# A change to a kernel

A Trainium2 kernel in Tile for eight cores. Each change is traced through the code before it is run; then its result is given, and at the end why.

## The inputs

From the reference program:

~~~python
kernel_name = 'mk_seq_postln_d1_jaxref_r4_9f0d09'
~~~

The reference program's inputs, by name, type and shape, before any split over the cores:

~~~text
L0_attn_query: bfloat16 [16, 512, 256]
L0_attn_wq: bfloat16 [256, 256]
L0_attn_wk: bfloat16 [256, 256]
L0_attn_wv: bfloat16 [256, 256]
L0_attn_wo: bfloat16 [256, 256]
L0_attn_Aq: bfloat16 [256, 8]
L0_attn_Bq: bfloat16 [8, 256]
L0_attn_Av: bfloat16 [256, 8]
L0_attn_Bv: bfloat16 [8, 256]
L0_ffn_W_exp: bfloat16 [256, 1024]
L0_ffn_b_exp: bfloat16 [1024]
L0_ffn_up_weights: bfloat16 [10, 512, 2, 2]
L0_ffn_up_bias: bfloat16 [1024]
L0_ffn_down_weights: bfloat16 [10, 512, 2, 2]
L0_ffn_W_con: bfloat16 [1024, 256]
L0_ffn_b_con: bfloat16 [256]
L0_ffn_down_bias: bfloat16 [256]
~~~

## The kernel

This version passes the check below.

~~~python
import math
import numpy as np
import ml_dtypes
from concourse import mybir
import concourse.bass as bass
from concourse import replica_groups as rg
from concourse.libnrt import PhysicalAddress
A = mybir.ActivationFunctionType
O = mybir.AluOpType
X = mybir.AxisListType.X
BF = mybir.dt.bfloat16
F32 = mybir.dt.float32
POOL = mybir.EngineType.Pool
SP = mybir.EngineType.SP
NB, T, D, H, DH, DHID = 2, 512, 256, 16, 16, 1024
EPS = 1e-5
bf16 = ml_dtypes.bfloat16
def input_shard_spec():
    return {"L0_attn_query": (("core_a", "core_b", "hbm"), None, None)}
def _target(arm, r):
    want = arm.logical - arm.logical % 8 + r
    return PhysicalAddress.from_phys(rg.logical_to_physical_core_id(want))
def _rope_tables():
    pos = np.arange(T, dtype=np.float32)
    i = np.arange(0, DH, 2, dtype=np.float32) / DH
    th = pos[:, None] / (np.float32(10000.0) ** i[None, :])
    sin, cos = np.sin(th).T, np.cos(th).T
    cos16 = np.repeat(cos, 2, axis=0)
    sin16 = np.repeat(sin, 2, axis=0)
    sin16[0::2] *= -1.0
    q = np.concatenate([cos16, sin16], 0)
    q = np.tile(q, (4, 1))
    return (
        q.astype(np.float32),
        np.tile(cos16, (8, 1)).astype(np.float32),
        np.tile(sin16, (8, 1)).astype(np.float32),
    )
def _sel_tables():
    fwd = np.zeros((16, 5, 2, 32), np.float32)
    bwd = np.zeros((16, 5, 2, 32), np.float32)
    for m in range(5):
        for x in range(32):
            fwd[x >> (m + 1), m, (x >> m) & 1, x] = 1.0
            bwd[x & ((1 << m) - 1), m, (x >> m) & 1, x] = 1.0
    return np.concatenate([fwd.reshape(16, -1), bwd.reshape(16, -1)], 1).astype(bf16)
def kernel(tc, ins, outs):
    nc = tc.nc
    import contextlib
    with contextlib.ExitStack() as st:
        _body(tc, nc, st, ins, outs[0])
def _body(tc, nc, st, ins, out):
    v, s, g, pe, sy = nc.vector, nc.scalar, nc.gpsimd, nc.tensor, nc.sync
    cst = st.enter_context(tc.sbuf_pool(name="cst", bufs=1))
    wk2 = st.enter_context(tc.sbuf_pool(name="wk2", bufs=2))
    wk4 = st.enter_context(tc.sbuf_pool(name="wk4", bufs=4))
    psc = st.enter_context(tc.psum_pool(name="psc", bufs=2))
    psg = st.enter_context(tc.psum_pool(name="psg", bufs=2))
    ppv = st.enter_context(tc.psum_pool(name="ppv", bufs=2))
    x = ins["L0_attn_query"]
    st.enter_context(nc.allow_non_contiguous_dma("small strided loads"))
    st.enter_context(nc.allow_low_precision("bf16 matmul operands"))
    xt = cst.tile([128, 8, D], BF, name="xt")
    xv = x.rearrange("b (j p) d -> p (b j) d", p=128)
    ident = cst.tile([128, 128], BF, name="ident")
    idd = nc.inline_tensor(np.eye(128).astype(bf16), name="c_ident")
    qtab, kcos, ksin = _rope_tables()
    d_qt = nc.inline_tensor(qtab, name="c_qtab")
    d_kc = nc.inline_tensor(kcos, name="c_kcos")
    d_ks = nc.inline_tensor(ksin, name="c_ksin")
    d_sel = nc.inline_tensor(_sel_tables(), name="c_sel")
    def wload(eng, key, name):
        t = cst.tile([128, 2, D], BF, name=name)
        eng.dma_start(out=t[:], in_=ins[key].rearrange("(k p) n -> p k n", p=128))
        return t
    sy.dma_start(out=ident[:], in_=idd[:, :])
    sy.dma_start(out=xt[:, 0:4, :], in_=xv[:, 0:4, :])
    wq = wload(s, "L0_attn_wq", "wq")
    aqv = cst.tile([128, 2, 2, 8], BF, name="aqv")
    bqv = cst.tile([8, 2, D], BF, name="bqv")
    for n, (a, b) in enumerate((("L0_attn_Aq", "L0_attn_Bq"), ("L0_attn_Av", "L0_attn_Bv"))):
        s.dma_start(out=aqv[:, n], in_=ins[a].rearrange("(k p) r -> p k r", p=128))
        s.dma_start(out=bqv[:, n], in_=ins[b][:, :])
    wkk = wload(s, "L0_attn_wk", "wkk")
    tq = cst.tile([128, T], F32, name="tq")
    sy.dma_start(out=tq[:], in_=d_qt[:, :])
    tkc = cst.tile([128, T], F32, name="tkc")
    tks = cst.tile([128, T], F32, name="tks")
    sy.dma_start(out=tkc[:], in_=d_kc[:, :])
    s.dma_start(out=tks[:], in_=d_ks[:, :])
    wv = wload(sy, "L0_attn_wv", "wv")
    wo = wload(sy, "L0_attn_wo", "wo")
    sy.dma_start(out=xt[:, 4:8, :], in_=xv[:, 4:8, :])
    wexp = cst.tile([128, 2, DHID], BF, name="wexp")
    sy.dma_start(out=wexp[:], in_=ins["L0_ffn_W_exp"].rearrange("(k p) n -> p k n", p=128))
    sel = cst.tile([16, 2, 5, 2, 32], BF, name="sel")
    sy.dma_start(out=sel[:].rearrange("p a b c d -> p (a b c d)"), in_=d_sel[:, :])
    wcon = cst.tile([128, 8, D], BF, name="wcon")
    wcv = ins["L0_ffn_W_con"].rearrange("(hi g l) d -> l hi g d", hi=32, g=8, l=4)
    for l in range(4):
        sy.dma_start(out=wcon[32 * l : 32 * l + 32], in_=wcv[l])
    bdat = [cst.tile([16, 31 * 128], BF, name=f"bdat{q}") for q in range(4)]
    def dslot(q, m):
        n = (1 << m) if q < 2 else (1 << (4 - m))
        order = range(5) if q < 2 else range(4, -1, -1)
        off = 0
        for mm in order:
            if mm == m:
                break
            off += (1 << mm) if q < 2 else (1 << (4 - mm))
        rows = (1 << (4 - m)) if q < 2 else (1 << m)
        return bdat[q][0:rows, off * 128 : (off + n) * 128].rearrange(
            "p (j b o i) -> p j b o i", j=n, b=32, o=2, i=2
        )
    uw, dw = ins["L0_ffn_up_weights"], ins["L0_ffn_down_weights"]
    for q in range(4):
        w = uw if q < 2 else dw
        for m in range(5):
            dst = dslot(q, m)
            if q % 2 == 1:
                src = w[5 + m].rearrange("(n j b) o i -> n j b o i", n=1 << (4 - m), j=1 << m, b=32)
            else:
                src = w[m].rearrange("(b n j) o i -> n j b o i", b=32, n=1 << (4 - m), j=1 << m)
            if q < 2:
                if q == 0:
                    for j in range(1 << m):
                        sy.dma_start(out=dst[:, j], in_=src[:, j])
                else:
                    sy.dma_start(out=dst.rearrange("p j b o i -> p (j b o i)"), in_=src.rearrange("n j b o i -> n (j b o i)"))
            else:
                srcp = src.rearrange("n j b o i -> j n b o i")
                if q == 2:
                    for j in range(1 << (4 - m)):
                        sy.dma_start(out=dst[:, j], in_=srcp[:, j])
                else:
                    sy.dma_start(
                        out=dst.rearrange("p j b o i -> p j (b o i)"), in_=srcp.rearrange("j n b o i -> j n (b o i)")
                    )
    bexp = cst.tile([128, 8], BF, name="bexp")
    sy.dma_start(out=bexp[:], in_=ins["L0_ffn_b_exp"].rearrange("(t p) -> p t", p=128))
    upb = cst.tile([1, DHID], BF, name="upb")
    sy.dma_start(out=upb[:], in_=ins["L0_ffn_up_bias"].rearrange("(a n) -> a n", a=1))
    obias = cst.tile([2, D], BF, name="obias")
    sy.dma_start(out=obias[0:1, :], in_=ins["L0_ffn_b_con"].rearrange("(a n) -> a n", a=1))
    sy.dma_start(out=obias[1:2, :], in_=ins["L0_ffn_down_bias"].rearrange("(a n) -> a n", a=1))
    ipad = cst.tile([128, 2, D], BF, name="ipad")
    g.memset(ipad[:], 0.0)
    onesr = cst.tile([2, 128], BF, name="onesr")
    g.memset(onesr[:], 1.0)
    neghalf = cst.tile([128, 1], F32, name="neghalf")
    g.memset(neghalf[:], -0.5)
    va = cst.tile([128, 8, H, DH + 1], BF, name="va")
    g.memset(va[:].rearrange("p a h e -> p (a h e)"), 1.0)
    for k in range(2):
        g.tensor_copy(ipad[:, k, 128 * k : 128 * k + 128], ident[:])
    bd = []
    for q in range(4):
        t = cst.tile([128, 8, 128], BF, name=f"bd{q}")
        g.memset(t[:].rearrange("p a b -> p (a b)"), 0.0)
        bd.append(t)
    pA = psg.tile([128, 1024], BF, name="pg")
    for n in range(2):
        for k in range(2):
            pe.transpose(pA[0:8, (2 * n + k) * 128 : (2 * n + k) * 128 + 128], aqv[:, n, k, :], ident[:])
    aT = cst.tile([8, 2, D], BF, name="aT")
    v.tensor_scalar(aT[:].rearrange("p a b -> p (a b)"), pA[0:8, 0:512], 4.0, None, O.mult)
    wqA = cst.tile([128, 2, H, 2, DH], BF, name="wqA")
    pW = psg.tile([128, 2, D], F32, name="pg")
    for k in range(2):
        pe.matmul(pW[:, k, :], aT[:, 0, 128 * k : 128 * k + 128], bqv[:, 0, :], start=True, stop=True)
    v.tensor_tensor(
        wqA[:, :, :, 0, :], pW[:].rearrange("p k (h d) -> p k h d", h=H), wq[:].rearrange("p k (h d) -> p k h d", h=H), O.add
    )
    def swap(eng, dst, src):
        for a in range(2):
            eng.tensor_copy(dst[a], src[1 - a])
    for k in range(2):
        sv = wqA[:, k, :, 0, :].rearrange("p h (i two) -> p h i two", two=2)
        dv = wqA[:, k, :, 1, :].rearrange("p h (i two) -> p h i two", two=2)
        swap(g, [dv[:, :, :, 0], dv[:, :, :, 1]], [sv[:, :, :, 0], sv[:, :, :, 1]])
    wkJ = cst.tile([128, 2, D], BF, name="wkJ")
    sv = wkk[:].rearrange("p k (n two) -> p (k n) two", two=2)
    dv = wkJ[:].rearrange("p k (n two) -> p (k n) two", two=2)
    swap(v, [dv[:, :, 0], dv[:, :, 1]], [sv[:, :, 0], sv[:, :, 1]])
    wve = cst.tile([128, 2, D], BF, name="wve")
    pW2 = psg.tile([128, 2, D], F32, name="pg")
    for k in range(2):
        pe.matmul(pW2[:, k, :], aT[:, 1, 128 * k : 128 * k + 128], bqv[:, 1, :], start=True, stop=True)
    v.tensor_tensor(wve[:], pW2[:], wv[:], O.add)
    xT = [cst.tile([128, 2, T], BF, name=f"xT{b}") for b in range(NB)]
    qT = [cst.tile([128, 4, T], BF, name=f"qT{b}") for b in range(NB)]
    kT = [cst.tile([128, 4, T], BF, name=f"kT{b}") for b in range(NB)]
    kd = [cst.tile([128, 2, T], BF, name=f"kd{b}") for b in range(NB)]
    def proj(b):
        px = psg.tile([128, 2, T], BF, name="pg")
        for i in range(4):
            for k in range(2):
                pe.transpose(px[:, k, 128 * i : 128 * i + 128], xt[:, 4 * b + i, 128 * k : 128 * k + 128], ident[:])
        v.tensor_copy(xT[b][:, 0], px[:, 0])
        s.copy(xT[b][:, 1], px[:, 1])
        for ht in range(2):
            pk = psg.tile([128, T], F32, name="pg")
            for k in range(2):
                pe.matmul(pk[:], wkk[:, k, 128 * ht : 128 * ht + 128], xT[b][:, k, :], start=k == 0, stop=k == 1)
            pj = psg.tile([128, T], F32, name="pg")
            for k in range(2):
                pe.matmul(pj[:], wkJ[:, k, 128 * ht : 128 * ht + 128], xT[b][:, k, :], start=k == 0, stop=k == 1)
            t1 = wk2.tile([128, T], BF, name="t1")
            t2 = wk2.tile([128, T], BF, name="t2")
            v.tensor_tensor(t1[:], pk[:], tkc[:], O.mult)
            v.tensor_tensor(t2[:], pj[:], tks[:], O.mult)
            v.tensor_tensor(kd[b][:, ht, :], t1[:], t2[:], O.add)
            for hh in range(8):
                h = 8 * ht + hh
                for c in range(2):
                    p0 = 32 * (h % 4) + 16 * c
                    sy.dma_start(out=kT[b][p0 : p0 + 16, h // 4, :], in_=kd[b][16 * hh : 16 * hh + 16, ht, :])
        for t4 in range(4):
            pq = psg.tile([128, T], F32, name="pg")
            for k in range(2):
                pe.matmul(
                    pq[:],
                    wqA[:, k, 4 * t4 : 4 * t4 + 4].rearrange("p h c d -> p (h c d)"),
                    xT[b][:, k, :],
                    start=k == 0,
                    stop=k == 1,
                )
            v.tensor_tensor(qT[b][:, t4, :], pq[:], tq[:], O.mult)
        for ip in range(2):
            pv_ = psg.tile([128, 2, D], F32, name="pg")
            for e in range(2):
                i = 2 * ip + e
                for k in range(2):
                    pe.matmul(pv_[:, e, :], xT[b][:, k, 128 * i : 128 * i + 128], wve[:, k, :], start=k == 0, stop=k == 1)
            v.tensor_copy(
                va[:, 4 * b + 2 * ip : 4 * b + 2 * ip + 2, :, 0:DH], pv_[:].rearrange("p e (h d) -> p e h d", h=H)
            )
    den = cst.tile([128, 8, H], F32, name="den")
    x1T = [cst.tile([128, 2, T], BF, name=f"x1T{b}") for b in range(NB)]
    def layernorm(ps, dst):
        stt = wk4.tile([128, 6], F32, name="stt")
        v.bn_stats(stt[:], ps)
        mv = wk4.tile([128, 2], F32, name="mv")
        v.bn_aggr(mv[:], stt[:])
        ve = wk4.tile([128, 1], F32, name="ve")
        g.tensor_scalar(ve[:], mv[:, 1:2], EPS, None, O.add)
        rs = wk4.tile([128, 1], F32, name="rs")
        g.tensor_tensor(rs[:], ve[:], neghalf[:], O.pow)
        v.tensor_scalar(dst, ps, mv[:, 0:1], rs[:], O.subtract, O.mult)
    def attn_tile(b, i):
        tt = 4 * b + i
        w = 128 * (i + 1)
        pvt = ppv.tile([128, H, DH + 1], F32, name="pv")
        nt4 = {0: 4, 1: 2, 2: 1, 3: 1}[i]
        for u in range(2 * 4 // nt4):
            rg0, t0 = 2 * (u % 2), nt4 * (u // 2)
            sc = psc.tile([128, 2, 512], F32, name="sc")
            for n in range(nt4):
                for j in range(i + 1):
                    for e in range(2):
                        r = 32 * (rg0 + e)
                        pe.matmul(
                            sc[:, e, n * w + 128 * j : n * w + 128 * j + 128],
                            kT[b][r : r + 32, t0 + n, 128 * j : 128 * j + 128],
                            qT[b][r : r + 32, t0 + n, 128 * i : 128 * i + 128],
                            start=True,
                            stop=True,
                            tile_position=(r, 0),
                        )
            pt = wk4.tile([128, 2, nt4, i + 1, 128], BF, name=f"pt{i}", tag="pt")
            s.activation(
                pt[:].rearrange("p e n j q -> p e (n j q)"), sc[:, :, 0 : nt4 * w], A.Exp, scale=0.25
            )
            dg = pt[:, :, :, i, :]
            g.affine_select(dg, dg, [[0, 2], [0, nt4], [1, 128]], O.is_ge, 0.0, base=0, channel_multiplier=-1)
            for n in range(nt4):
                for e in range(2):
                    h = 4 * (t0 + n) + rg0 + e
                    for j in range(i + 1):
                        pe.matmul(pvt[:, h, :], pt[:, e, n, j, :], va[:, 4 * b + j, h, :], start=j == 0, stop=j == i)
        v.tensor_copy(den[:, tt, :], pvt[:, :, DH])
        rec = wk2.tile([128, H], F32, name="rec")
        v.reciprocal(rec[:], den[:, tt, :])
        at = wk2.tile([128, H, DH], BF, name="at")
        v.tensor_tensor(at[:], pvt[:, :, 0:DH], rec[:].unsqueeze(2).to_broadcast([128, H, DH]), O.mult)
        pT = psg.tile([128, 2, 128], BF, name="pg")
        for k in range(2):
            pe.transpose(pT[:, k, :], at[:].rearrange("p h d -> p (h d)")[:, 128 * k : 128 * k + 128], ident[:])
        aTt = wk2.tile([128, 2, 128], BF, name="aTt")
        v.tensor_copy(aTt[:], pT[:])
        po = psg.tile([128, D], F32, name="pg")
        for k in range(2):
            pe.matmul(po[:], aTt[:, k, :], wo[:, k, :], start=k == 0, stop=False)
        for k in range(2):
            pe.matmul(po[:], xT[b][:, k, 128 * i : 128 * i + 128], ipad[:, k, :], start=False, stop=k == 1)
        x1 = wk2.tile([128, D], BF, name="x1")
        layernorm(po[:], x1[:])
        pT2 = psg.tile([128, 2, 128], BF, name="pg")
        for k in range(2):
            pe.transpose(pT2[:, k, :], x1[:, 128 * k : 128 * k + 128], ident[:])
        v.tensor_copy(x1T[b][:, :, 128 * i : 128 * i + 128], pT2[:])
    W1 = cst.tile([128, 2, DHID], BF, name="W1")
    W2 = cst.tile([128, 8, D], BF, name="W2")
    b1 = cst.tile([128, 8], F32, name="b1")
    def fold():
        pb = cst.tile([128, 32, 32], BF, name="pb")
        prev = {}
        for step in range(5):
            n = 1 << step
            pf = psc.tile([128, 2, 512], F32, name="sc")
            for q in range(4):
                m = step if q < 2 else 4 - step
                rows = 16 >> step
                rows = (1 << (4 - m)) if q < 2 else (1 << m)
                dat = dslot(q, m)
                for half in range((n + 7) // 8):
                    j0, j1 = 8 * half, min(8 * half + 8, n)
                    for z in range(2):
                        src = dat[:, j0:j1, :, :, z] if q < 2 else dat[:, j0:j1, :, z, :]
                        pe.matmul(
                            pf[32 * q : 32 * q + 32, half, 0 : (j1 - j0) * 64].rearrange(
                                "p (j b z) -> p j b z", j=j1 - j0, b=32
                            ),
                            sel[0:rows, q // 2, m, z, :],
                            src,
                            start=z == 0,
                            stop=z == 1,
                            tile_position=(0, 32 * q),
                        )
            pfv = pf[:].rearrange("p e n -> p (e n)")[:, 0 : n * 64].rearrange("p (j b z) -> p j b z", j=n, b=32)
            cur = cst.tile([128, 32, 2 * n], F32, name=f"prod{step}") if step < 4 else pb
            for d in range(2):
                ps_ = slice(64 * d, 64 * d + 64)
                if step == 0:
                    v.tensor_copy(cur[ps_], pfv[ps_, 0])
                    continue
                for z in range(2):
                    if d == 0:
                        o = cur[ps_, :, z * n : z * n + n]
                    else:
                        o = cur[ps_].rearrange("p b (j z) -> p b j z", z=2)[:, :, :, z]
                    v.tensor_tensor(o, prev[0][ps_], pfv[ps_, :, :, z].rearrange("p j b -> p b j"), O.mult)
            prev[0] = cur
        for q in range(4):
            for l in range(4):
                sy.dma_start(
                    out=bd[q][32 * l : 32 * l + 32, :, 32 * l : 32 * l + 32],
                    in_=pb[32 * q : 32 * q + 32].rearrange("p (t l) c -> p l t c", l=4)[:, l],
                )
        weT = cst.tile([128, 8, D + 1], BF, name="weT", tag="f0")
        v.tensor_copy(weT[:, :, D], bexp[:])
        for t2 in range(2):
            pt_ = psg.tile([128, 4, D], BF, name="pg")
            for t in range(4):
                for k in range(2):
                    pe.transpose(
                        pt_[:, t, 128 * k : 128 * k + 128], wexp[:, k, 128 * (4 * t2 + t) : 128 * (4 * t2 + t) + 128], ident[:]
                    )
            v.tensor_copy(weT[:, 4 * t2 : 4 * t2 + 4, 0:D], pt_[:])
        yT = cst.tile([128, 8, D + 1], BF, name="yT", tag="f1")
        for t in range(8):
            py = psg.tile([128, D + 1], F32, name="pg")
            pe.matmul(py[:], bd[0][:, t, :], weT[:, t, :], start=True, stop=True)
            v.tensor_copy(yT[:, t, :], py[:])
        yP = cst.tile([128, 8, D + 1], BF, name="yP", tag="f2")
        for a in range(4):
            for l in range(4):
                for g8 in range(8):
                    sy.dma_start(
                        out=yP[32 * l + a : 32 * l + 32 : 4, g8, :] if False else yP[bass.ds(32 * l + a, 8, 4), g8, :],
                        in_=yT[32 * a + 4 * g8 + l : 32 * a + 4 * g8 + l + 1, :, :],
                    )
        for dh in range(2):
            W1v = W1[:, dh, :].rearrange("p (hi g l) -> p g l hi", hi=32, g=8)
            for g2 in range(2):
                pw = psg.tile([128, 4, 128], F32, name="pg")
                for gg in range(4):
                    pe.matmul(
                        pw[:, gg, :], yP[:, 4 * g2 + gg, 128 * dh : 128 * dh + 128], bd[1][:, 4 * g2 + gg, :], start=True, stop=True
                    )
                v.tensor_copy(W1v[:, 4 * g2 : 4 * g2 + 4], pw[:].rearrange("p g (l hi) -> p g l hi", l=4))
        b1r = cst.tile([1, DHID], BF, name="b1r")
        b1v = b1r[:].rearrange("p (hi g l) -> p g l hi", hi=32, g=8)
        for g2 in range(2):
            pw = psg.tile([128, 4, 128], F32, name="pg")
            for gg in range(4):
                pe.matmul(pw[0:1, gg, :], yP[:, 4 * g2 + gg, D : D + 1], bd[1][:, 4 * g2 + gg, :], start=True, stop=True)
            v.tensor_copy(b1v[:, 4 * g2 : 4 * g2 + 4], pw[0:1].rearrange("p g (l hi) -> p g l hi", l=4))
        pb1 = psg.tile([128, 8], F32, name="pg")
        for t in range(8):
            pe.matmul(pb1[:, t : t + 1], b1r[:, 128 * t : 128 * t + 128], onesr[0:1, 0:1], start=True, stop=False)
            pe.matmul(pb1[:, t : t + 1], upb[:, 128 * t : 128 * t + 128], onesr[0:1, 0:1], start=False, stop=True)
        v.tensor_copy(b1[:], pb1[:])
        z_ = cst.tile([128, 8, D], BF, name="z_", tag="f0")
        for g8 in range(8):
            pz = psg.tile([128, D], F32, name="pg")
            pe.matmul(pz[:], bd[3][:, g8, :], wcon[:, g8, :], start=True, stop=True)
            v.tensor_copy(z_[:, g8, :], pz[:])
        zP = cst.tile([128, 8, D], BF, name="zP", tag="f1")
        for a in range(4):
            for l in range(4):
                for g8 in range(8):
                    sy.dma_start(
                        out=zP[32 * a + 4 * g8 + l : 32 * a + 4 * g8 + l + 1, :, :],
                        in_=z_[bass.ds(32 * l + a, 8, 4), g8, :],
                    )
        for t in range(8):
            pw = psg.tile([128, D], F32, name="pg")
            pe.matmul(pw[:], bd[2][:, t, :], zP[:, t, :], start=True, stop=True)
            v.tensor_copy(W2[:, t, :], pw[:])
    oall = cst.tile([128, 8, D], BF, name="oall")
    recv = cst.tile([128, 8, 8, D], BF, name="recv")
    def ffn(b, i0, i1):
        n = 128 * (i1 - i0)
        gT = wk2.tile([128, 8, T], BF, name="gT")
        for ht in range(8):
            ph = psg.tile([128, T], F32, name="pg")
            for k in range(2):
                pe.matmul(
                    ph[:, 0:n], W1[:, k, 128 * ht : 128 * ht + 128], x1T[b][:, k, 128 * i0 : 128 * i1], start=k == 0, stop=k == 1
                )
            s.activation(gT[:, ht, 0:n], ph[:, 0:n], A.Gelu, bias=b1[:, ht : ht + 1])
        for i in range(i0, i1):
            py = psg.tile([128, D], F32, name="pg")
            q = 128 * (i - i0)
            for ht in range(8):
                pe.matmul(py[:], gT[:, ht, q : q + 128], W2[:, ht, :], start=ht == 0, stop=False)
            for k in range(2):
                pe.matmul(py[:], x1T[b][:, k, 128 * i : 128 * i + 128], ipad[:, k, :], start=False, stop=False)
            pe.matmul(py[:], onesr[:], obias[:], start=False, stop=True)
            layernorm(py[:], oall[:, 4 * b + i, :])
    pid = sy.partition_id()
    def send(cc, h, t0, t1):
        for arm in tc.SwitchCoreId([POOL], n=128):
            me = arm.logical % 8
            pa = _target(arm, 0)
            if me != 0:
                mask = rg.get_dma_mask_from_physical(arm.pa.phys, pa.phys)
                cc.remote_dma(
                    recv[:, me, t0:t1, :],
                    oall[:, t0:t1, :],
                    remote_sem=cc.sems[h],
                    pid=pa.pnc,
                    routing_id=pa.rid,
                    dma_engine_mask=mask,
                )
            else:
                if h == 0:
                    cc.wait_entry_barrier(synchronizes=[recv[:]])
                cc.wait_inc(cc.sems[h], 3 * 16 + 4 * 8, acquire=[recv[:, :, t0:t1, :]])
        ov = out.rearrange("(r b) (j p) d -> r p (b j) d", r=8, p=128)
        with tc.If(pid == 0):
            for r in range(8):
                src = oall[:, t0:t1, :] if r == 0 else recv[:, r, t0:t1, :]
                sy.dma_start(out=ov[r][:, t0:t1, :], in_=src)
    g.memset(recv[:, :, 0, 0:1], 0.0)
    proj(0)
    for i in range(4):
        attn_tile(0, i)
    proj(1)
    fold()
    for i in range(4):
        attn_tile(1, i)
    with tc.collective(replica_groups=[list(range(8))], shared_outs=[recv[:]], sems=2) as cc:
        ffn(0, 0, 4)
        send(cc, 0, 0, 4)
        ffn(1, 0, 4)
        send(cc, 1, 4, 8)
~~~

## The check

Each version is built for the chip and then run in the instruction-level simulator with its race detector on. The run must end, and the outputs must be finite and agree with the reference within bounds. A version can fail by a data race, a semaphore race, a deadlock, NaN or inf, wrong values, a read of memory that it has not written, or a refusal by the build. The simulator fills memory that was never written with NaN and refuses most reads of bytes that still belong to an earlier tile. Tile gives a tile its slot at its first write; tiles of one tag take their slots in the order in which the code first writes them, while other ready work may be reordered; a deadlock over slots is found when the kernel is built.

## Change 1, to the kernel above

~~~diff
--- before.py
+++ after.py
@@ -28,21 +28,16 @@
     cos16 = np.repeat(cos, 2, axis=0)
     sin16 = np.repeat(sin, 2, axis=0)
     sin16[0::2] *= -1.0
-    q = np.concatenate([cos16, sin16], 0)
-    q = np.tile(q, (4, 1))
-    return (
-        q.astype(np.float32),
-        np.tile(cos16, (8, 1)).astype(np.float32),
-        np.tile(sin16, (8, 1)).astype(np.float32),
-    )
-def _sel_tables():
-    fwd = np.zeros((16, 5, 2, 32), np.float32)
-    bwd = np.zeros((16, 5, 2, 32), np.float32)
-    for m in range(5):
-        for x in range(32):
-            fwd[x >> (m + 1), m, (x >> m) & 1, x] = 1.0
-            bwd[x & ((1 << m) - 1), m, (x >> m) & 1, x] = 1.0
-    return np.concatenate([fwd.reshape(16, -1), bwd.reshape(16, -1)], 1).astype(bf16)
+    q = np.stack([cos16, sin16], 1).reshape(32, T)
+    return np.stack([np.tile(q, (4, 1)), np.tile(cos16, (8, 1)), np.tile(sin16, (8, 1))], 1).astype(bf16)
+def _ipad():
+    e = np.zeros((128, 2, D), np.float32)
+    for k in range(2):
+        e[:, k, 128 * k : 128 * k + 128] = np.eye(128)
+    return e.astype(bf16)
+def _diag(t, rows, l):
+    v = t[rows].rearrange("p (t x) -> p t x", x=132)[:, :, l : l + 128]
+    return v.rearrange("p t (j h) -> p j t h", h=32)[:, :, :, 0]
 def kernel(tc, ins, outs):
     nc = tc.nc
     import contextlib
@@ -59,123 +54,92 @@
     x = ins["L0_attn_query"]
     st.enter_context(nc.allow_non_contiguous_dma("small strided loads"))
     st.enter_context(nc.allow_low_precision("bf16 matmul operands"))
+    drm = st.enter_context(tc.tile_pool(name="drm", bufs=1, space=bass.MemoryType.DRAM))
+    w2d = drm.tile([8, 4, 32, D], BF, name="w2d")
     xt = cst.tile([128, 8, D], BF, name="xt")
     xv = x.rearrange("b (j p) d -> p (b j) d", p=128)
-    ident = cst.tile([128, 128], BF, name="ident")
-    idd = nc.inline_tensor(np.eye(128).astype(bf16), name="c_ident")
-    qtab, kcos, ksin = _rope_tables()
-    d_qt = nc.inline_tensor(qtab, name="c_qtab")
-    d_kc = nc.inline_tensor(kcos, name="c_kcos")
-    d_ks = nc.inline_tensor(ksin, name="c_ksin")
-    d_sel = nc.inline_tensor(_sel_tables(), name="c_sel")
+    ipad = cst.tile([128, 2, D], BF, name="ipad")
+    ident = ipad[:, 0, 0:128]
+    d_ip = nc.inline_tensor(_ipad(), name="c_ipad")
+    d_tab = nc.inline_tensor(_rope_tables(), name="c_rope")
     def wload(eng, key, name):
         t = cst.tile([128, 2, D], BF, name=name)
         eng.dma_start(out=t[:], in_=ins[key].rearrange("(k p) n -> p k n", p=128))
         return t
-    sy.dma_start(out=ident[:], in_=idd[:, :])
-    sy.dma_start(out=xt[:, 0:4, :], in_=xv[:, 0:4, :])
-    wq = wload(s, "L0_attn_wq", "wq")
+    sy.dma_start(out=ipad[:], in_=d_ip[:, :, :])
+    s.dma_start(out=xt[:, 0:4, :], in_=xv[:, 0:4, :])
+    wkk = wload(sy, "L0_attn_wk", "wkk")
     aqv = cst.tile([128, 2, 2, 8], BF, name="aqv")
     bqv = cst.tile([8, 2, D], BF, name="bqv")
     for n, (a, b) in enumerate((("L0_attn_Aq", "L0_attn_Bq"), ("L0_attn_Av", "L0_attn_Bv"))):
         s.dma_start(out=aqv[:, n], in_=ins[a].rearrange("(k p) r -> p k r", p=128))
         s.dma_start(out=bqv[:, n], in_=ins[b][:, :])
-    wkk = wload(s, "L0_attn_wk", "wkk")
-    tq = cst.tile([128, T], F32, name="tq")
-    sy.dma_start(out=tq[:], in_=d_qt[:, :])
-    tkc = cst.tile([128, T], F32, name="tkc")
-    tks = cst.tile([128, T], F32, name="tks")
-    sy.dma_start(out=tkc[:], in_=d_kc[:, :])
-    s.dma_start(out=tks[:], in_=d_ks[:, :])
-    wv = wload(sy, "L0_attn_wv", "wv")
+    tab = cst.tile([128, 3, T], BF, name="tab")
+    sy.dma_start(out=tab[:], in_=d_tab[:, :, :])
+    tq, tkc, tks = tab[:, 0], tab[:, 1], tab[:, 2]
+    wq = wload(sy, "L0_attn_wq", "wq")
+    wv = wload(s, "L0_attn_wv", "wv")
     wo = wload(sy, "L0_attn_wo", "wo")
     sy.dma_start(out=xt[:, 4:8, :], in_=xv[:, 4:8, :])
+    W4 = cst.tile([128, 80, 4], BF, name="W4")
+    uw, dw = ins["L0_ffn_up_weights"], ins["L0_ffn_down_weights"]
+    for q, w in ((0, uw), (2, dw)):
+        g.dma_start(
+            out=W4[32 * q : 32 * q + 32].rearrange("b (m e) o -> b m (e o)", m=5),
+            in_=w[0:5].rearrange("m (b e) o i -> b m (e o i)", e=16),
+        )
+        sy.dma_start(out=W4[32 * q + 32 : 32 * q + 64], in_=w[5:10].rearrange("m (e b) o i -> b (m e) (o i)", e=16))
     wexp = cst.tile([128, 2, DHID], BF, name="wexp")
     sy.dma_start(out=wexp[:], in_=ins["L0_ffn_W_exp"].rearrange("(k p) n -> p k n", p=128))
-    sel = cst.tile([16, 2, 5, 2, 32], BF, name="sel")
-    sy.dma_start(out=sel[:].rearrange("p a b c d -> p (a b c d)"), in_=d_sel[:, :])
+    weT = cst.tile([128, 8, D + 1], BF, name="weT")
+    sy.dma_start(out=weT[:, :, D], in_=ins["L0_ffn_b_exp"].rearrange("(t p) -> p t", p=128))
     wcon = cst.tile([128, 8, D], BF, name="wcon")
     wcv = ins["L0_ffn_W_con"].rearrange("(hi g l) d -> l hi g d", hi=32, g=8, l=4)
     for l in range(4):
         sy.dma_start(out=wcon[32 * l : 32 * l + 32], in_=wcv[l])
-    bdat = [cst.tile([16, 31 * 128], BF, name=f"bdat{q}") for q in range(4)]
-    def dslot(q, m):
-        n = (1 << m) if q < 2 else (1 << (4 - m))
-        order = range(5) if q < 2 else range(4, -1, -1)
-        off = 0
-        for mm in order:
-            if mm == m:
-                break
-            off += (1 << mm) if q < 2 else (1 << (4 - mm))
-        rows = (1 << (4 - m)) if q < 2 else (1 << m)
-        return bdat[q][0:rows, off * 128 : (off + n) * 128].rearrange(
-            "p (j b o i) -> p j b o i", j=n, b=32, o=2, i=2
-        )
-    uw, dw = ins["L0_ffn_up_weights"], ins["L0_ffn_down_weights"]
-    for q in range(4):
-        w = uw if q < 2 else dw
-        for m in range(5):
-            dst = dslot(q, m)
-            if q % 2 == 1:
-                src = w[5 + m].rearrange("(n j b) o i -> n j b o i", n=1 << (4 - m), j=1 << m, b=32)
-            else:
-                src = w[m].rearrange("(b n j) o i -> n j b o i", b=32, n=1 << (4 - m), j=1 << m)
-            if q < 2:
-                if q == 0:
-                    for j in range(1 << m):
-                        sy.dma_start(out=dst[:, j], in_=src[:, j])
-                else:
-                    sy.dma_start(out=dst.rearrange("p j b o i -> p (j b o i)"), in_=src.rearrange("n j b o i -> n (j b o i)"))
-            else:
-                srcp = src.rearrange("n j b o i -> j n b o i")
-                if q == 2:
-                    for j in range(1 << (4 - m)):
-                        sy.dma_start(out=dst[:, j], in_=srcp[:, j])
-                else:
-                    sy.dma_start(
-                        out=dst.rearrange("p j b o i -> p j (b o i)"), in_=srcp.rearrange("j n b o i -> j n (b o i)")
-                    )
-    bexp = cst.tile([128, 8], BF, name="bexp")
-    sy.dma_start(out=bexp[:], in_=ins["L0_ffn_b_exp"].rearrange("(t p) -> p t", p=128))
-    upb = cst.tile([1, DHID], BF, name="upb")
-    sy.dma_start(out=upb[:], in_=ins["L0_ffn_up_bias"].rearrange("(a n) -> a n", a=1))
+    upb = cst.tile([128, 8], BF, name="upb")
+    ubv = ins["L0_ffn_up_bias"].rearrange("(hi g j) -> j hi g", hi=32, g=8, j=4)
+    for j in range(4):
+        sy.dma_start(out=upb[32 * j : 32 * j + 32, :], in_=ubv[j])
     obias = cst.tile([2, D], BF, name="obias")
     sy.dma_start(out=obias[0:1, :], in_=ins["L0_ffn_b_con"].rearrange("(a n) -> a n", a=1))
     sy.dma_start(out=obias[1:2, :], in_=ins["L0_ffn_down_bias"].rearrange("(a n) -> a n", a=1))
-    ipad = cst.tile([128, 2, D], BF, name="ipad")
-    g.memset(ipad[:], 0.0)
+    pidg = g.partition_id()
     onesr = cst.tile([2, 128], BF, name="onesr")
     g.memset(onesr[:], 1.0)
     neghalf = cst.tile([128, 1], F32, name="neghalf")
     g.memset(neghalf[:], -0.5)
     va = cst.tile([128, 8, H, DH + 1], BF, name="va")
-    g.memset(va[:].rearrange("p a h e -> p (a h e)"), 1.0)
-    for k in range(2):
-        g.tensor_copy(ipad[:, k, 128 * k : 128 * k + 128], ident[:])
-    bd = []
-    for q in range(4):
-        t = cst.tile([128, 8, 128], BF, name=f"bd{q}")
-        g.memset(t[:].rearrange("p a b -> p (a b)"), 0.0)
-        bd.append(t)
+    g.memset(va[:, :, :, DH], 1.0)
+    L0 = cst.tile([128, 1056], BF, name="L0")
+    L3 = cst.tile([128, 1056], BF, name="L3")
+    BD1 = cst.tile([128, 4, 32], BF, name="BD1")
+    BD2 = cst.tile([128, 4, 32], BF, name="BD2")
+    snd = cst.tile([128, D + 2], BF, name="snd")
+    snd2 = cst.tile([128, D], BF, name="snd2")
+    for t in (L0, L3):
+        g.memset(t[:], 0.0)
+    for t in (BD1, BD2):
+        g.memset(t[:].rearrange("p b c -> p (b c)"), 0.0)
     pA = psg.tile([128, 1024], BF, name="pg")
     for n in range(2):
         for k in range(2):
-            pe.transpose(pA[0:8, (2 * n + k) * 128 : (2 * n + k) * 128 + 128], aqv[:, n, k, :], ident[:])
+            pe.transpose(pA[0:8, (2 * n + k) * 128 : (2 * n + k) * 128 + 128], aqv[:, n, k, :], ident)
     aT = cst.tile([8, 2, D], BF, name="aT")
     v.tensor_scalar(aT[:].rearrange("p a b -> p (a b)"), pA[0:8, 0:512], 4.0, None, O.mult)
-    wqA = cst.tile([128, 2, H, 2, DH], BF, name="wqA")
+    wqA = cst.tile([128, 2, H, DH, 2], BF, name="wqA")
     pW = psg.tile([128, 2, D], F32, name="pg")
     for k in range(2):
         pe.matmul(pW[:, k, :], aT[:, 0, 128 * k : 128 * k + 128], bqv[:, 0, :], start=True, stop=True)
     v.tensor_tensor(
-        wqA[:, :, :, 0, :], pW[:].rearrange("p k (h d) -> p k h d", h=H), wq[:].rearrange("p k (h d) -> p k h d", h=H), O.add
+        wqA[:, :, :, :, 0], pW[:].rearrange("p k (h d) -> p k h d", h=H), wq[:].rearrange("p k (h d) -> p k h d", h=H), O.add
     )
     def swap(eng, dst, src):
         for a in range(2):
             eng.tensor_copy(dst[a], src[1 - a])
     for k in range(2):
-        sv = wqA[:, k, :, 0, :].rearrange("p h (i two) -> p h i two", two=2)
-        dv = wqA[:, k, :, 1, :].rearrange("p h (i two) -> p h i two", two=2)
+        sv = wqA[:, k, :, :, 0].rearrange("p h (i two) -> p h i two", two=2)
+        dv = wqA[:, k, :, :, 1].rearrange("p h (i two) -> p h i two", two=2)
         swap(g, [dv[:, :, :, 0], dv[:, :, :, 1]], [sv[:, :, :, 0], sv[:, :, :, 1]])
     wkJ = cst.tile([128, 2, D], BF, name="wkJ")
     sv = wkk[:].rearrange("p k (n two) -> p (k n) two", two=2)
@@ -194,7 +158,7 @@
         px = psg.tile([128, 2, T], BF, name="pg")
         for i in range(4):
             for k in range(2):
-                pe.transpose(px[:, k, 128 * i : 128 * i + 128], xt[:, 4 * b + i, 128 * k : 128 * k + 128], ident[:])
+                pe.transpose(px[:, k, 128 * i : 128 * i + 128], xt[:, 4 * b + i, 128 * k : 128 * k + 128], ident)
         v.tensor_copy(xT[b][:, 0], px[:, 0])
         s.copy(xT[b][:, 1], px[:, 1])
         for ht in range(2):
@@ -206,25 +170,23 @@
                 pe.matmul(pj[:], wkJ[:, k, 128 * ht : 128 * ht + 128], xT[b][:, k, :], start=k == 0, stop=k == 1)
             t1 = wk2.tile([128, T], BF, name="t1")
             t2 = wk2.tile([128, T], BF, name="t2")
-            v.tensor_tensor(t1[:], pk[:], tkc[:], O.mult)
-            v.tensor_tensor(t2[:], pj[:], tks[:], O.mult)
+            v.tensor_tensor(t1[:], pk[:], tkc, O.mult)
+            v.tensor_tensor(t2[:], pj[:], tks, O.mult)
             v.tensor_tensor(kd[b][:, ht, :], t1[:], t2[:], O.add)
-            for hh in range(8):
-                h = 8 * ht + hh
-                for c in range(2):
-                    p0 = 32 * (h % 4) + 16 * c
-                    sy.dma_start(out=kT[b][p0 : p0 + 16, h // 4, :], in_=kd[b][16 * hh : 16 * hh + 16, ht, :])
+        for c in range(2):
+            for a in range(2):
+                sy.dma_start(out=kT[b][bass.ds(c, 64, 2), a::2, :], in_=kd[b][64 * a : 64 * a + 64, :, :])
         for t4 in range(4):
             pq = psg.tile([128, T], F32, name="pg")
             for k in range(2):
                 pe.matmul(
                     pq[:],
-                    wqA[:, k, 4 * t4 : 4 * t4 + 4].rearrange("p h c d -> p (h c d)"),
+                    wqA[:, k, 4 * t4 : 4 * t4 + 4].rearrange("p h d c -> p (h d c)"),
                     xT[b][:, k, :],
                     start=k == 0,
                     stop=k == 1,
                 )
-            v.tensor_tensor(qT[b][:, t4, :], pq[:], tq[:], O.mult)
+            v.tensor_tensor(qT[b][:, t4, :], pq[:], tq, O.mult)
         for ip in range(2):
             pv_ = psg.tile([128, 2, D], F32, name="pg")
             for e in range(2):
@@ -284,7 +246,7 @@
         v.tensor_tensor(at[:], pvt[:, :, 0:DH], rec[:].unsqueeze(2).to_broadcast([128, H, DH]), O.mult)
         pT = psg.tile([128, 2, 128], BF, name="pg")
         for k in range(2):
-            pe.transpose(pT[:, k, :], at[:].rearrange("p h d -> p (h d)")[:, 128 * k : 128 * k + 128], ident[:])
+            pe.transpose(pT[:, k, :], at[:].rearrange("p h d -> p (h d)")[:, 128 * k : 128 * k + 128], ident)
         aTt = wk2.tile([128, 2, 128], BF, name="aTt")
         v.tensor_copy(aTt[:], pT[:])
         po = psg.tile([128, D], F32, name="pg")
@@ -296,117 +258,77 @@
         layernorm(po[:], x1[:])
         pT2 = psg.tile([128, 2, 128], BF, name="pg")
         for k in range(2):
-            pe.transpose(pT2[:, k, :], x1[:, 128 * k : 128 * k + 128], ident[:])
+            pe.transpose(pT2[:, k, :], x1[:, 128 * k : 128 * k + 128], ident)
         v.tensor_copy(x1T[b][:, :, 128 * i : 128 * i + 128], pT2[:])
-    W1 = cst.tile([128, 2, DHID], BF, name="W1")
+    recvW = cst.tile([128, 8, 258], BF, name="recvW")
     W2 = cst.tile([128, 8, D], BF, name="W2")
     b1 = cst.tile([128, 8], F32, name="b1")
     def fold():
-        pb = cst.tile([128, 32, 32], BF, name="pb")
-        prev = {}
-        for step in range(5):
-            n = 1 << step
-            pf = psc.tile([128, 2, 512], F32, name="sc")
-            for q in range(4):
-                m = step if q < 2 else 4 - step
-                rows = 16 >> step
-                rows = (1 << (4 - m)) if q < 2 else (1 << m)
-                dat = dslot(q, m)
-                for half in range((n + 7) // 8):
-                    j0, j1 = 8 * half, min(8 * half + 8, n)
-                    for z in range(2):
-                        src = dat[:, j0:j1, :, :, z] if q < 2 else dat[:, j0:j1, :, z, :]
-                        pe.matmul(
-                            pf[32 * q : 32 * q + 32, half, 0 : (j1 - j0) * 64].rearrange(
-                                "p (j b z) -> p j b z", j=j1 - j0, b=32
-                            ),
-                            sel[0:rows, q // 2, m, z, :],
-                            src,
-                            start=z == 0,
-                            stop=z == 1,
-                            tile_position=(0, 32 * q),
+        W4v = W4[:].rearrange("p (m e) (o i) -> p m e o i", m=5, o=2)
+        prev = None
+        for m in range(5):
+            nb, r = 1 << (4 - m), 1 << m
+            cur = cst.tile([128, 32, 2 << m], F32 if m < 4 else BF, name=f"prod{m}")
+            if m == 0:
+                g.tensor_copy(cur[:].rearrange("p (n i) o -> p n i o", i=2), W4v[:, 0].rearrange("p n o i -> p n i o"))
+            else:
+                cv = cur[:].rearrange("p (n i r) (o f) -> p n i r o f", i=2, r=r, o=2)
+                pv_ = prev[:].rearrange("p (n i r) f -> p n i r f", i=2, r=r)
+                wv_ = W4v[:, m].rearrange("p (n f) o i -> p n f o i", n=nb)
+                for i in range(2):
+                    for o in range(2):
+                        g.tensor_tensor(
+                            cv[:, :, i, :, o, :],
+                            pv_[:, :, i],
+                            wv_[:, :, :, o, i].unsqueeze(2).to_broadcast([128, nb, r, r]),
+                            O.mult,
                         )
-            pfv = pf[:].rearrange("p e n -> p (e n)")[:, 0 : n * 64].rearrange("p (j b z) -> p j b z", j=n, b=32)
-            cur = cst.tile([128, 32, 2 * n], F32, name=f"prod{step}") if step < 4 else pb
-            for d in range(2):
-                ps_ = slice(64 * d, 64 * d + 64)
-                if step == 0:
-                    v.tensor_copy(cur[ps_], pfv[ps_, 0])
-                    continue
-                for z in range(2):
-                    if d == 0:
-                        o = cur[ps_, :, z * n : z * n + n]
-                    else:
-                        o = cur[ps_].rearrange("p b (j z) -> p b j z", z=2)[:, :, :, z]
-                    v.tensor_tensor(o, prev[0][ps_], pfv[ps_, :, :, z].rearrange("p j b -> p b j"), O.mult)
-            prev[0] = cur
-        for q in range(4):
-            for l in range(4):
-                sy.dma_start(
-                    out=bd[q][32 * l : 32 * l + 32, :, 32 * l : 32 * l + 32],
-                    in_=pb[32 * q : 32 * q + 32].rearrange("p (t l) c -> p l t c", l=4)[:, l],
-                )
-        weT = cst.tile([128, 8, D + 1], BF, name="weT", tag="f0")
-        v.tensor_copy(weT[:, :, D], bexp[:])
+            prev = cur
+        PT = cst.tile([128, 32, 32], BF, name="PT")
+        v.transpose(PT[0:64], prev[0:64].rearrange("p a b -> p b a"))
+        v.transpose(PT[64:128], prev[64:128])
+        for l in range(4):
+            ql = slice(32 * l, 32 * l + 32)
+            g.tensor_copy(
+                _diag(L0, ql, l),
+                PT[0:32, bass.ds(pidg * 4, 4), l::4],
+            )
+            g.tensor_copy(BD1[ql, l, :], PT[32:64, :, bass.ds(pidg * 4 + l, 1)].rearrange("p a b -> p (a b)"))
+            g.tensor_copy(BD2[ql, l, :], PT[64:96, :, bass.ds(pidg * 4 + l, 1)].rearrange("p a b -> p (a b)"))
+            g.tensor_copy(_diag(L3, ql, l), PT[96:128, bass.ds(pidg * 4, 4), l::4])
         for t2 in range(2):
             pt_ = psg.tile([128, 4, D], BF, name="pg")
             for t in range(4):
                 for k in range(2):
                     pe.transpose(
-                        pt_[:, t, 128 * k : 128 * k + 128], wexp[:, k, 128 * (4 * t2 + t) : 128 * (4 * t2 + t) + 128], ident[:]
+                        pt_[:, t, 128 * k : 128 * k + 128], wexp[:, k, 128 * (4 * t2 + t) : 128 * (4 * t2 + t) + 128], ident
                     )
-            v.tensor_copy(weT[:, 4 * t2 : 4 * t2 + 4, 0:D], pt_[:])
-        yT = cst.tile([128, 8, D + 1], BF, name="yT", tag="f1")
+            (v.tensor_copy, s.copy)[t2](weT[:, 4 * t2 : 4 * t2 + 4, 0:D], pt_[:])
+        py = psg.tile([128, D + 1], F32, name="pg")
         for t in range(8):
-            py = psg.tile([128, D + 1], F32, name="pg")
-            pe.matmul(py[:], bd[0][:, t, :], weT[:, t, :], start=True, stop=True)
-            v.tensor_copy(yT[:, t, :], py[:])
-        yP = cst.tile([128, 8, D + 1], BF, name="yP", tag="f2")
-        for a in range(4):
-            for l in range(4):
-                for g8 in range(8):
-                    sy.dma_start(
-                        out=yP[32 * l + a : 32 * l + 32 : 4, g8, :] if False else yP[bass.ds(32 * l + a, 8, 4), g8, :],
-                        in_=yT[32 * a + 4 * g8 + l : 32 * a + 4 * g8 + l + 1, :, :],
-                    )
-        for dh in range(2):
-            W1v = W1[:, dh, :].rearrange("p (hi g l) -> p g l hi", hi=32, g=8)
-            for g2 in range(2):
-                pw = psg.tile([128, 4, 128], F32, name="pg")
-                for gg in range(4):
-                    pe.matmul(
-                        pw[:, gg, :], yP[:, 4 * g2 + gg, 128 * dh : 128 * dh + 128], bd[1][:, 4 * g2 + gg, :], start=True, stop=True
-                    )
-                v.tensor_copy(W1v[:, 4 * g2 : 4 * g2 + 4], pw[:].rearrange("p g (l hi) -> p g l hi", l=4))
-        b1r = cst.tile([1, DHID], BF, name="b1r")
-        b1v = b1r[:].rearrange("p (hi g l) -> p g l hi", hi=32, g=8)
-        for g2 in range(2):
-            pw = psg.tile([128, 4, 128], F32, name="pg")
-            for gg in range(4):
-                pe.matmul(pw[0:1, gg, :], yP[:, 4 * g2 + gg, D : D + 1], bd[1][:, 4 * g2 + gg, :], start=True, stop=True)
-            v.tensor_copy(b1v[:, 4 * g2 : 4 * g2 + 4], pw[0:1].rearrange("p g (l hi) -> p g l hi", l=4))
-        pb1 = psg.tile([128, 8], F32, name="pg")
+            pe.matmul(py[:], L0[:, 128 * t : 128 * t + 128], weT[:, t, :], start=t == 0, stop=t == 7)
+        yP = cst.tile([128, D + 1], BF, name="yP")
+        v.tensor_copy(yP[:], py[:])
+        pw = psg.tile([128, D + 1], F32, name="pg")
+        b1m = BD1[:].rearrange("p j h -> p (j h)")
+        for k in range(2):
+            pe.matmul(pw[:, 128 * k : 128 * k + 128], yP[:, 128 * k : 128 * k + 128], b1m, start=True, stop=True)
+        pe.matmul(pw[:, D : D + 1], b1m, yP[:, D : D + 1], start=True, stop=True)
+        v.tensor_copy(snd[:, 0:D], pw[:, 0:D])
+        v.tensor_copy(snd[:, D : D + 2].bitcast(F32), pw[:, D : D + 1])
+        pz = psg.tile([128, D], F32, name="pg")
         for t in range(8):
-            pe.matmul(pb1[:, t : t + 1], b1r[:, 128 * t : 128 * t + 128], onesr[0:1, 0:1], start=True, stop=False)
-            pe.matmul(pb1[:, t : t + 1], upb[:, 128 * t : 128 * t + 128], onesr[0:1, 0:1], start=False, stop=True)
-        v.tensor_copy(b1[:], pb1[:])
-        z_ = cst.tile([128, 8, D], BF, name="z_", tag="f0")
-        for g8 in range(8):
-            pz = psg.tile([128, D], F32, name="pg")
-            pe.matmul(pz[:], bd[3][:, g8, :], wcon[:, g8, :], start=True, stop=True)
-            v.tensor_copy(z_[:, g8, :], pz[:])
-        zP = cst.tile([128, 8, D], BF, name="zP", tag="f1")
-        for a in range(4):
-            for l in range(4):
-                for g8 in range(8):
-                    sy.dma_start(
-                        out=zP[32 * a + 4 * g8 + l : 32 * a + 4 * g8 + l + 1, :, :],
-                        in_=z_[bass.ds(32 * l + a, 8, 4), g8, :],
-                    )
-        for t in range(8):
-            pw = psg.tile([128, D], F32, name="pg")
-            pe.matmul(pw[:], bd[2][:, t, :], zP[:, t, :], start=True, stop=True)
-            v.tensor_copy(W2[:, t, :], pw[:])
+            pe.matmul(pz[:], L3[:, 128 * t : 128 * t + 128], wcon[:, t, :], start=t == 0, stop=t == 7)
+        zP = cst.tile([128, D], BF, name="zP")
+        v.tensor_copy(zP[:], pz[:])
+        pw2 = psg.tile([128, D], F32, name="pg")
+        pe.matmul(pw2[:], BD2[:].rearrange("p j h -> p (j h)"), zP[:], start=True, stop=True)
+        v.tensor_copy(snd2[:], pw2[:])
+    def gathered():
+        wd = w2d[:].rearrange("r a l d -> (r a) (l d)").rearrange("h (g j d) -> j h g d", g=8, j=4)
+        for j in range(4):
+            (sy if j % 2 else s).dma_start(out=W2[32 * j : 32 * j + 32], in_=wd[j])
+        v.tensor_tensor(b1[:], recvW[:, :, 256:258].bitcast(F32).rearrange("p r o -> p (r o)"), upb[:], O.add)
     oall = cst.tile([128, 8, D], BF, name="oall")
     recv = cst.tile([128, 8, 8, D], BF, name="recv")
     def ffn(b, i0, i1):
@@ -416,7 +338,7 @@
             ph = psg.tile([128, T], F32, name="pg")
             for k in range(2):
                 pe.matmul(
-                    ph[:, 0:n], W1[:, k, 128 * ht : 128 * ht + 128], x1T[b][:, k, 128 * i0 : 128 * i1], start=k == 0, stop=k == 1
+                    ph[:, 0:n], recvW[:, ht, 128 * k : 128 * k + 128], x1T[b][:, k, 128 * i0 : 128 * i1], start=k == 0, stop=k == 1
                 )
             s.activation(gT[:, ht, 0:n], ph[:, 0:n], A.Gelu, bias=b1[:, ht : ht + 1])
         for i in range(i0, i1):
@@ -454,12 +376,24 @@
                 sy.dma_start(out=ov[r][:, t0:t1, :], in_=src)
     g.memset(recv[:, :, 0, 0:1], 0.0)
     proj(0)
-    for i in range(4):
-        attn_tile(0, i)
-    proj(1)
+    attn_tile(0, 0)
+    attn_tile(0, 1)
     fold()
-    for i in range(4):
-        attn_tile(1, i)
+    with tc.collective(replica_groups=[list(range(8))], shared_outs=[recvW[:], w2d[:]], sems=2) as cc:
+        n1 = cc.remote_dma_broadcast_einops(recvW[:], snd[:], remote_sem=cc.sems[0], repeat="R p f -> S p R f")
+        n2 = cc.remote_dma_broadcast_einops(
+            w2d[:].rearrange("r a l d -> r (a l) d"), snd2[:], remote_sem=cc.sems[1], repeat="R p f -> S R p f"
+        )
+        attn_tile(0, 2)
+        attn_tile(0, 3)
+        proj(1)
+        attn_tile(1, 0)
+        attn_tile(1, 1)
+        cc.wait_inc(cc.sems[0], n1, acquire=[recvW[:]])
+        cc.wait_inc(cc.sems[1], n2, acquire=[w2d[:]])
+        gathered()
+        attn_tile(1, 2)
+        attn_tile(1, 3)
     with tc.collective(replica_groups=[list(range(8))], shared_outs=[recv[:]], sems=2) as cc:
         ffn(0, 0, 4)
         send(cc, 0, 0, 4)
~~~

### Trace

1. Hunks in order.
 - Tables: rope becomes bf16 [128,3,T] with cos and sin rows interleaved; `_sel_tables` goes; `_ipad` and `_diag` are new.
 - Loads: `ipad` comes from DRAM and `ident` is `ipad[:, 0, 0:128]`; `W4` [128,80,4] replaces `bdat`; `upb` becomes [128,8]; a DRAM tile `w2d` [8,4,32,D] appears.
 - Memsets: `va` ones only in column DH; `L0`, `L3`, `BD1`, `BD2` are zeroed; `pidg` is read on GpSimd.
 - `wqA` is reordered to (h,d,c); the `kT` fill becomes 4 DMAs per b.
 - `fold` computes one eighth of W1 and W2 per core into `snd`, `snd2`.
 - A first collective broadcasts these to `recvW` and `w2d`; `gathered` fills `W2` and `b1`.
 - `ffn` reads `recvW` in place of W1.

2. Does the interleaved q match k? `np.stack([cos16, sin16], 1).reshape(32, T)` puts row 2d+c at table c. The lhsT view `"p h d c -> p (h d c)"` puts output 32h+2d+c there too. For k, `kT[b][bass.ds(c, 64, 2), a::2, :]` writes partition 2k+c from `kd` partition 64a+k. With k=0 this is partition c; with k=17, head 4a+1, d=1, it is 34+c = 32*1+2*1+c; with k=63 it is 126+c. Free index a+2*ht equals h//4 for h=8ht+4a+k//16. Both sides are [64,2,512]. The four writes cover all 128 partitions and all four t4, so no unwritten row reaches the score matmul.

3. Are the rope tables in bf16 too coarse? Each product carries about 0.4 percent at most, and `t1`, `t2` were bf16 before. The softmax output then joins a residual and a LayerNorm. This adds a rounding of a size already present.

4. Is `va` fully written? Ones go to `va[:, :, :, DH]`. `proj` writes `[..., 0:DH]` for tiles 4b to 4b+3 in two trips. `attn_tile(0, ...)` reads only tiles 0 to 3, after `proj(0)`; b=1 likewise. `ident` is the identity since `e[:, 0, 0:128]` is eye.

5. Fold data. For q=0, `w[0:5]` is split `(b e)` with e=16, which agrees with the removed `(b n j)`. For q=1, `(e b)` gives b lowest, and the merge `(m e)` has m stride 512 pairs = 16*32, so it merges. Each partition then holds one block's 80 2x2 matrices.

6. Product loop. m=0: cur[2n+i, o] = W[n][o][i], shape [32,2]. m=1: nb=8, r=2; prev is [32,2], viewed (n i r)=8*2*2, f=2; the weight view e=(n f)=8*2; each write is [128,8,2,2]. m=4: nb=1, r=16; prev has 16 columns, cur [32,32] in bf16. Column o*r+f is the output position and row (n i r) the input. Operands are all SBUF on GpSimd; the chain through SBUF is tracked by Tile. Correct matrix per block.

7. Transpose orientation. The VectorE transpose works on 32x32 blocks. Input `prev[0:64]` viewed (out, in) gives PT[32q+in, out, blk] for q=0,1. `prev[64:128]` unrearranged gives PT[32q+out, in, blk] for q=2,3. Dimensions 64x1024 divide by 32.

8. Does the 132 stride disagree with the 128-column windows? `_diag` writes column 132t+l+32j. That is 128t + (32j+4t+l). At t=0,l=0,j=0 it is 0; at t=7,l=3,j=3 it is 896+127. So each entry stays in window t, at output row 32j+(4t+l). The tile has 8*132=1056 columns, and the slice `l : l + 128` reaches at most 131. Shapes of source and destination are both [32,4,8].

9. L0 contraction: row 32l+a of `weT[:, t]` is hidden 32(4t+l)+a. Eight accumulated matmuls yield yP[32j+blk] for low output 4pid+j. `BD1[32l+in, l, out]` uses block 4pid+l, so pw column 32j+hi is hidden 32hi+4pid+j. The two k halves and the bias column each start and stop singly in one bank: 257*4 = 1028 bytes. A later `start` clears bits but not data, as the Trainium skill's PSUM page states, so completed columns survive.

10. Consumers. `recvW[:, ht, 128k:...]` has hidden (j,hi) for ht=r. `upb[32j+hi, g]` is index 32hi+4g+j. `W2[32j+hi, g]` comes from wd with h=(r a), l=(g j). Producer: L3 gives pz[32j+low] for hi=4pid+j, `wcon[32l+hi, g]` matches L3's row 32l+out, window g. BD2 then gives row 32j+low_in, written to `r (a l)`. All three agree.

11. Bias bits: `snd[:, D : D + 2].bitcast(F32)` begins at byte 512, and recvW's rows step 516 bytes, a multiple of 4. Could the broadcast, which carries these as bf16, show a NaN? A low half may hold a NaN pattern, but a copy keeps bits, and the only arithmetic reads the fp32 view. Whether a DMA is tested for finiteness is not settled by the printed lines; this remains a small risk.

12. Collective. Who orders a peer's write into `recvW`? Nothing earlier reads or writes `recvW` or `w2d`. Readers `gathered` and `ffn` come after `cc.wait_inc(cc.sems[0], n1, acquire=[recvW[:]])` and the same for `w2d` with n2. Two semaphores, one per broadcast, so increments of one cannot satisfy the other. The old explicit `wait_entry_barrier` stood in core 0's branch, the only arm without a sending call; here every core sends. How the broadcast handshakes internally is not printed. All eight cores run the same sequence, so no core omits its send.

13. New operand legality. GpSimd's compute touches only SBUF, among it W4, the `prod` tiles, PT, L0, L3, BD. PSUM evacuations are on `v` and `s`. Dynamic `bass.ds(pidg * 4, 4)` uses a GpSimd register in GpSimd instructions; 28+4 = 32 fits. Copies from PT partitions 0:32 to L0 32l move between aligned 32-groups, and Tile supplies the waits between Pool instructions.

14. Slots: `psg` tags keep two one-bank slots. In `fold`, py is copied to yP before pz needs a third slot; pw is copied before pw2. The old f0 to f2 tags vanish and SBUF use shrinks, as bdat alone was 31,744 bytes. `snd` and `snd2` have a single writer phase.

15. Forecast: the permutations close numerically and the waits cover both shared buffers. The riskiest access is the remote write into `recvW` with its fp32 bias bits; its reads are closed by `cc.wait_inc(..., acquire=[recvW[:]])`. Residual doubt lies in the broadcast call, the finiteness test and builder acceptance of the dynamic slices. A pass is the likelier result.

Verdict before the run: it passes the check (chance of passing: 72 in 100).

### Result

The version produced NaN or inf.

~~~text
concourse.bass_interp.WorkerFailure: Worker process crashed during simulation: 1 (exit code 1), 2 (exit code 1)
Worker 1 raised bass_rust.NonfiniteError: snd_170 has 1 nan elements, 0.0030281007751937986%
(The other workers' errors are in this exception's `raised`, and on stderr.)
~~~

## Trying a fix

Step 11 found this risk: `snd_170` is `snd`, and one of its 128 x 258 = 33,024 bf16 elements is 0.003028 percent, a NaN-patterned half of the bitcast fp32 bias. Worker 2's error is not printed. The repair sends two true bf16 numbers, value and remainder, in both columns.

~~~diff
--- before.py
+++ after.py
@@ -315,6 +315,6 @@
             pe.matmul(pw[:, 128 * k : 128 * k + 128], yP[:, 128 * k : 128 * k + 128], b1m, start=True, stop=True)
         pe.matmul(pw[:, D : D + 1], b1m, yP[:, D : D + 1], start=True, stop=True)
-        v.tensor_copy(snd[:, 0:D], pw[:, 0:D])
-        v.tensor_copy(snd[:, D : D + 2].bitcast(F32), pw[:, D : D + 1])
+        v.tensor_copy(snd[:, 0 : D + 1], pw[:, 0 : D + 1])
+        v.tensor_tensor(snd[:, D + 1 : D + 2], pw[:, D : D + 1], snd[:, D : D + 1], O.subtract)
         pz = psg.tile([128, D], F32, name="pg")
         for t in range(8):
@@ -329,5 +329,6 @@
         for j in range(4):
             (sy if j % 2 else s).dma_start(out=W2[32 * j : 32 * j + 32], in_=wd[j])
-        v.tensor_tensor(b1[:], recvW[:, :, 256:258].bitcast(F32).rearrange("p r o -> p (r o)"), upb[:], O.add)
+        v.tensor_tensor(b1[:], recvW[:, :, 256], recvW[:, :, 257], O.add)
+        v.tensor_tensor(b1[:], b1[:], upb[:], O.add)
     oall = cst.tile([128, 8, D], BF, name="oall")
     recv = cst.tile([128, 8, 8, D], BF, name="recv")
~~~

Every element of `snd` is now a finite bf16 number, and both bias columns are written before the broadcast. The sum of the two restores the bias to about 16 bits, finer than the bf16 `b1r` of the original. Shapes, message sizes and counts stay as they were. The new risk is small; a second fault in the broadcast, the `w2d` path or the second collective may have been hidden by the early stop. Chance of passing: 77 in 100.

The patched version passed the check.

The run confirms that `snd` and everything after it now pass; it was not run on a chip. The patch cures the fault: both bias columns hold true bf16 numbers, so no raw fp32 half is left in the buffer. It gives up the bit-exact fp32 bias and adds one VectorE instruction at the receiver; the sender still has two, with a subtraction in place of the bitcast copy. The printed code bitcasts nowhere else, so no other place needs mending.

## Why change 1 failed

The message shows that all of `snd` was tested for finiteness as bf16 elements; that the receiver later reads two of the columns as fp32 did not exempt them. It does not name the access that tripped; likely it is the broadcast's read of `snd[:]`. Before the change the bias never left its core: it went through `b1r` as rounded bf16 values and reached `b1` as real fp32, so no half-word was stored as a number.

On a chip this would be harmless and only the checker objects: the Trainium skill's DMA page gives memcpy as the default operation, and the only arithmetic reads the fp32 view.

The trace in hindsight. Step 11 reached the place and the mechanism, then left it as "a small risk" without counting.

If the low bits are spread evenly, a half is a NaN with chance 127/32768, about 0.0039. `snd` has 128 such halves per core, so about 0.5 are expected on each core and about 4 over eight cores. At least one was nearly certain. The declaration `snd = cst.tile([128, D + 2], BF, name="snd")` and the broadcast of `snd[:]` showed that the bytes move as bf16, under a check that fails on NaN. Step 15 therefore ranked the fault too low.

Step 12 holds. `cc.wait_inc` by default holds no engine; the reads of `recvW` and `w2d` wait because `acquire=` names those buffers. The patched version passed with those waits unchanged.

To carry over. When a change packs fp32 bits into a bf16 tile that is then moved or read as bf16, multiply the chance of a NaN pattern in the low half (about 1 in 258) by the number of values over all cores before calling it small.
